# Waits between the GpSimd constant fills, and sequencer increments after grouped waits in the gather, normalize and statistics loops of a two-layer GNN kernel

A Trainium2 kernel in raw Bass, reviewed for correctness before it was run.

## The reference

~~~python
import numpy as np
import jax
import jax.numpy as jnp
def _softmax(x, axis=-1):
    return jax.nn.softmax(x, axis=axis)
def _gelu(x):
    return jax.nn.gelu(x, approximate=True)
def _silu(x):
    return jax.nn.silu(x)
def _sigmoid(x):
    return jax.nn.sigmoid(x)
def _layernorm(x, axis=-1, eps=1e-05):
    m = jnp.mean(x, axis=axis, keepdims=True)
    v = jnp.var(x, axis=axis, keepdims=True)
    return (x - m) / jnp.sqrt(v + eps)
def _scatter_add(tgt, idx, src, axis=0):
    return tgt.at[idx].add(src)
def _segment_sum(src, seg, n):
    return jax.ops.segment_sum(src, seg, n)
kernel_name = 'mk_gnn_resnorm_d2_gnn_r8_ebab64'
def setup_inputs(seed: int=0):
    np.random.seed(seed)
    _w = jnp.asarray
    def _rec_inputs():
        import jax
        import jax.numpy as jnp
        _gk = jax.random.key(seed)
        x = -0.0001006 + 1 * jax.random.normal(jax.random.fold_in(_gk, 1), (12500, 96), jnp.float32)
        src = jax.random.randint(jax.random.fold_in(_gk, 2), (200000,), 0, 12500, jnp.int32)
        dst = jax.random.randint(jax.random.fold_in(_gk, 3), (200000,), 0, 12500, jnp.int32)
        _o = jnp.argsort(dst, stable=True)
        src = src[_o]
        dst = dst[_o]
        edge_attr_17 = jax.random.uniform(jax.random.fold_in(_gk, 11), (200000, 17), jnp.float32, 0.0, 1)
        edge_attr_32 = 0.000196303 + 1.00016 * jax.random.normal(jax.random.fold_in(_gk, 12), (200000, 32), jnp.float32)
        return (x, src, dst, edge_attr_17, edge_attr_32)
    x, src, dst, edge_attr_17, edge_attr_32 = _rec_inputs()
    def _L0_gnn_setup():
        import jax, jax.numpy as jnp
        import numpy as np
        N_NODES = 6250
        N_EDGES = 100000
        IN_DIM = 96
        OUT_DIM = 96
        EDGE_DIM = 32
        BN_EPS = 1e-05
        key = jax.random.key(seed)
        ks = jax.random.split(key, 12)
        x = jax.random.normal(ks[0], (N_NODES, IN_DIM), dtype=jnp.float32)
        edge_index = jax.random.randint(ks[1], (2, N_EDGES), 0, N_NODES, dtype=jnp.int64)
        edge_attr = jax.random.normal(ks[2], (N_EDGES, EDGE_DIM), dtype=jnp.float32)
        We = jax.random.normal(ks[3], (EDGE_DIM, IN_DIM), dtype=jnp.float32) / np.sqrt(EDGE_DIM)
        be = jnp.zeros((IN_DIM,), dtype=jnp.float32)
        W1 = jax.random.normal(ks[4], (IN_DIM, OUT_DIM), dtype=jnp.float32) / np.sqrt(IN_DIM)
        b1 = jnp.zeros((OUT_DIM,), dtype=jnp.float32)
        W2 = jax.random.normal(ks[5], (OUT_DIM, OUT_DIM), dtype=jnp.float32) / np.sqrt(OUT_DIM)
        b2 = jnp.zeros((OUT_DIM,), dtype=jnp.float32)
        gamma = jnp.ones((OUT_DIM,), dtype=jnp.float32)
        beta = jnp.zeros((OUT_DIM,), dtype=jnp.float32)
        return {'x': x, 'edge_index': edge_index, 'edge_attr': edge_attr, 'We': We, 'be': be, 'W1': W1, 'b1': b1, 'W2': W2, 'b2': b2, 'gamma': gamma, 'beta': beta}
    _L0_gnn_all = _L0_gnn_setup()
    _L0_gnn_in = {k: v for k, v in _L0_gnn_all.items() if k in ('We', 'be', 'W1', 'b1', 'W2', 'b2', 'gamma', 'beta')}
    del _L0_gnn_all
    def _L1_gnn_setup():
        import jax, jax.numpy as jnp
        import numpy as np
        N = 6250
        E = 100000
        D = 96
        ED = 17
        key = jax.random.key(seed)
        ks = jax.random.split(key, 12)
        x = jax.random.normal(ks[0], (N, D), dtype=jnp.float32)
        edge_index = jax.random.randint(ks[1], (2, E), 0, N, dtype=jnp.int64)
        edge_attr = jax.random.uniform(ks[2], (E, ED), dtype=jnp.float32)
        s = 1.0 / np.sqrt(ED)
        W1 = jax.random.uniform(ks[3], (D, ED), jnp.float32, -s, s)
        b1 = jax.random.uniform(ks[4], (D,), jnp.float32, -s, s)
        s = 1.0 / np.sqrt(D)
        W2 = jax.random.uniform(ks[5], (D, D), jnp.float32, -s, s)
        b2 = jax.random.uniform(ks[6], (D,), jnp.float32, -s, s)
        Ws = jax.random.uniform(ks[7], (D, D), jnp.float32, -s, s)
        bs = jax.random.uniform(ks[8], (D,), jnp.float32, -s, s)
        Wn = jax.random.uniform(ks[9], (D, D), jnp.float32, -s, s)
        bn = jax.random.uniform(ks[10], (D,), jnp.float32, -s, s)
        return {'x': x, 'edge_index': edge_index, 'edge_attr': edge_attr, 'W1': W1, 'b1': b1, 'W2': W2, 'b2': b2, 'Ws': Ws, 'bs': bs, 'Wn': Wn, 'bn': bn}
    _L1_gnn_all = _L1_gnn_setup()
    _L1_gnn_in = {k: v for k, v in _L1_gnn_all.items() if k in ('W1', 'b1', 'W2', 'b2', 'Ws', 'bs', 'Wn', 'bn')}
    del _L1_gnn_all
    return {'x': x, 'src': src, 'dst': dst, 'edge_attr_17': edge_attr_17, 'edge_attr_32': edge_attr_32, 'L0_gnn_We': _L0_gnn_in['We'], 'L0_gnn_be': _L0_gnn_in['be'], 'L0_gnn_W1': _L0_gnn_in['W1'], 'L0_gnn_b1': _L0_gnn_in['b1'], 'L0_gnn_W2': _L0_gnn_in['W2'], 'L0_gnn_b2': _L0_gnn_in['b2'], 'L0_gnn_gamma': _L0_gnn_in['gamma'], 'L0_gnn_beta': _L0_gnn_in['beta'], 'L1_gnn_W1': _L1_gnn_in['W1'], 'L1_gnn_b1': _L1_gnn_in['b1'], 'L1_gnn_W2': _L1_gnn_in['W2'], 'L1_gnn_b2': _L1_gnn_in['b2'], 'L1_gnn_Ws': _L1_gnn_in['Ws'], 'L1_gnn_bs': _L1_gnn_in['bs'], 'L1_gnn_Wn': _L1_gnn_in['Wn'], 'L1_gnn_bn': _L1_gnn_in['bn']}
def reference(x, src, dst, edge_attr_17, edge_attr_32, L0_gnn_We, L0_gnn_be, L0_gnn_W1, L0_gnn_b1, L0_gnn_W2, L0_gnn_b2, L0_gnn_gamma, L0_gnn_beta, L1_gnn_W1, L1_gnn_b1, L1_gnn_W2, L1_gnn_b2, L1_gnn_Ws, L1_gnn_bs, L1_gnn_Wn, L1_gnn_bn):
    import jax
    import jax.numpy as jnp
    def _L0_gnn_ref(x, edge_index, edge_attr, We, be, W1, b1, W2, b2, gamma, beta):
        import jax, jax.numpy as jnp
        import numpy as np
        N_NODES = 6250
        N_EDGES = 100000
        IN_DIM = 96
        OUT_DIM = 96
        EDGE_DIM = 32
        BN_EPS = 1e-05
        src = edge_index[0]
        dst = edge_index[1]
        msg = jax.nn.relu(x[src] + edge_attr @ We + be)
        aggr = jax.ops.segment_sum(msg, dst, num_segments=x.shape[0])
        h = x + aggr
        h = jax.nn.relu(h @ W1 + b1) @ W2 + b2
        mean = jnp.mean(h, axis=0)
        var = jnp.mean(jnp.square(h - mean), axis=0)
        h = (h - mean) * jax.lax.rsqrt(var + BN_EPS) * gamma + beta
        return jax.nn.relu(h)
    def _L1_gnn_ref(x, edge_index, edge_attr, W1, b1, W2, b2, Ws, bs, Wn, bn):
        import jax, jax.numpy as jnp
        import numpy as np
        N = 6250
        E = 100000
        D = 96
        ED = 17
        src, dst = (edge_index[0], edge_index[1])
        h = jax.nn.relu(edge_attr @ W1.T + b1)
        w = h @ W2.T + b2
        msg = w * x[src]
        agg = jax.ops.segment_sum(msg, dst, num_segments=x.shape[0])
        return jax.nn.relu(x @ Ws.T + bs + agg @ Wn.T + bn)
    edge_index = jnp.stack([src, dst])
    x = _layernorm(x + _L0_gnn_ref(x, edge_index, edge_attr_32, L0_gnn_We, L0_gnn_be, L0_gnn_W1, L0_gnn_b1, L0_gnn_W2, L0_gnn_b2, L0_gnn_gamma, L0_gnn_beta), axis=-1)
    x = _layernorm(x + _L1_gnn_ref(x, edge_index, edge_attr_17, L1_gnn_W1, L1_gnn_b1, L1_gnn_W2, L1_gnn_b2, L1_gnn_Ws, L1_gnn_bs, L1_gnn_Wn, L1_gnn_bn), axis=-1)
    return x
_drawn_inputs = setup_inputs
def setup_inputs(seed=0):
    import zlib
    import numpy as np
    out = dict(_drawn_inputs(seed))
    spreads = {'L0_gnn_be': (0.0, 0.1),
     'L0_gnn_b1': (0.0, 0.8),
     'L0_gnn_b2': (0.0, 0.8),
     'L0_gnn_gamma': (1.0, 0.2),
     'L0_gnn_beta': (0.0, 0.1)}
    factors = {}
    for name, (base, spread) in spreads.items():
        noise = np.random.default_rng([zlib.crc32(name.encode()), seed]).standard_normal(out[name].shape)
        drawn = base * np.exp(spread * noise) if base else spread * noise
        out[name] = jnp.asarray(drawn.astype(out[name].dtype))
    for name, factor in factors.items():
        out[name] = (out[name] * factor).astype(out[name].dtype)
    return out
~~~

## The kernel before

This version failed with a data race:

~~~text
RaceCondition: Serialization hazard (Pool instruction with Q7 core 0 writing SBUF partitions 96-111 then Pool instruction with Q7 core 6 writing SBUF partitions 96-111): the earlier instruction is Pool instruction #15 and engine Pool is only synchronized with Pool instructions through #13 when the current instruction issues; two Q7 cores both reading, or both writing, the same 16 SBUF partitions at the same time can corrupt data and hang the Pool engine (seen on trn2 hardware). Make the Pool engine wait for the earlier instruction's completion before it issues the current one.
Earlier instruction:
I-760 :  PL Memset out=[dt.float32@hT_set+98304:[[1024, 1], [1, 1024]]] mode=Const constant=1065353216  update:S[consts_set]++1
Current instruction:
I-761 :  PL Memset out=[dt.float32@eps_c_set:[[1, 128], [1, 1]]] mode=Const constant=925353388  update:S[consts_set]++1
~~~

~~~python
import concourse.bass as bass
from concourse import mybir
from contextlib import ExitStack
def gnn_two_layers_kernel(
    nc: bass.Bass,
    x: bass.AP,
    src: bass.AP,
    dst: bass.AP,
    edge_attr_17: bass.AP,
    edge_attr_32: bass.AP,
    We: bass.AP,
    be: bass.AP,
    W1: bass.AP,
    b1: bass.AP,
    W2: bass.AP,
    b2: bass.AP,
    gamma: bass.AP,
    beta: bass.AP,
    V1T: bass.AP,
    c1: bass.AP,
    V2T: bass.AP,
    c2: bass.AP,
    WsT: bass.AP,
    bs: bass.AP,
    WnT: bass.AP,
    bn: bass.AP,
    out: bass.AP,
):
    f32 = mybir.dt.float32
    i32 = mybir.dt.int32
    u32 = mybir.dt.uint32
    ALU = mybir.AluOpType
    ACT = mybir.ActivationFunctionType
    AX = mybir.AxisListType
    ds = bass.ds
    P = 128
    N, D = x.shape
    E, F0 = edge_attr_32.shape
    F1 = edge_attr_17.shape[1]
    TILES = 8
    HALF = TILES // 2
    BLOCK = P * TILES
    BLOCKS = -(-E // BLOCK)
    RING = 4
    ROUNDS = BLOCKS // RING
    assert ROUNDS * RING == BLOCKS
    WINDOW = 96
    SHARED = (BLOCKS * BLOCK - E) // TILES
    EPS = 1e-5
    KN = 4
    PN = 125
    CHUNK = KN * PN
    CHUNKS = N // CHUNK
    CHUNK_ROUNDS = CHUNKS // RING
    assert CHUNKS * CHUNK == N and CHUNKS == CHUNK_ROUNDS * RING + 1
    SPLIT = 112
    BLK_A = P
    BLK_B = BLOCKS - BLK_A
    ea_rows = [edge_attr_32.rearrange("(r j) f -> r (j f)", j=TILES),
               edge_attr_17.rearrange("(r j) f -> r (j f)", j=TILES)]
    EA_LAST = E // TILES - P
    x1 = nc.dram_tensor("x1_rows", (N, D), f32).ap()
    def rows_of(table):
        return table.rearrange("(q k) f -> q (k f)", k=KN)
    ctx = ExitStack()
    with ctx:
        def sb(name, shape, dt=f32):
            return ctx.enter_context(nc.sbuf_tensor(name, shape, dt))
        def sem(name):
            return ctx.enter_context(nc.semaphore(name))
        ident = sb("ident", [P, P])
        ones = sb("ones", [P, P])
        iota_row = sb("iota_row", [P, WINDOW])
        We_diag = sb("We_diag", [P, HALF * D])
        be_row = sb("be_row", [P, HALF * D])
        pick0 = sb("pick0", [P, P])
        W1_s = sb("W1_s", [D, D])
        W2_s = sb("W2_s", [D, D])
        V1_pad = sb("V1_pad", [HALF * F1, HALF, D])
        V2_s = sb("V2_s", [D + 1, D])
        Ws_s = sb("Ws_s", [D, D])
        Wn_s = sb("Wn_s", [D, D])
        cols = sb("cols", [D, 8])
        b1_c, b2_c, gamma_c, beta_c, c1_c, bs_c, bn_c = (cols[:, n:n + 1] for n in range(7))
        eps_c = sb("eps_c", [P, 1])
        bias_out = sb("bias_out", [D, 1])
        scale_bn = sb("scale_bn", [D, 1])
        shift_bn = sb("shift_bn", [D, 1])
        bn_tmp = sb("bn_tmp", [D, 2])
        srcA = sb("srcA", [BLK_A, BLOCK], i32)
        srcB = sb("srcB", [BLK_B, BLOCK], i32)
        dstA = sb("dstA", [BLK_A, BLOCK], i32)
        dstB = sb("dstB", [BLK_B, BLOCK], i32)
        rowsf = sb("rowsf", [P, 4, BLOCK])
        reach = sb("reach", [P, 2, 2])
        reach_i = sb("reach_i", [P, 2, 2], i32)
        meta = sb("meta", [1, 2 * BLOCKS], i32)
        diag_lo = sb("diag_lo", [P, 2, P])
        lo_all = sb("lo_all", [P, BLOCKS])
        src_all = sb("src_all", [P, (BLOCKS + RING) * TILES], i32)
        rel_all = sb("rel_all", [P, BLOCKS * TILES])
        aggA = sb("aggA", [D, N + WINDOW])
        aggB = sb("aggB", [D, N + WINDOW])
        idx = sb("idx", [P, RING, TILES], i32)
        g = sb("g", [P, RING, TILES * D])
        ea = sb("ea", [P, RING, TILES * F0])
        eaT = sb("eaT", [P, 2, 2 * P])
        hT = sb("hT", [D + 1, BLOCK])
        rel = sb("rel", [P, TILES])
        rel_far = sb("rel_far", [P, TILES])
        onehot = sb("onehot", [P, TILES, WINDOW])
        xr = sb("xr", [PN, RING, KN * D])
        hid = sb("hid", [D, 2, CHUNK])
        bnst = sb("bnst", [D, CHUNKS * 6])
        bnmv = sb("bnmv", [D, 2])
        z = sb("z", [D, 2, KN * PN])
        y = sb("y", [PN, 2, KN * D])
        yn = sb("yn", [PN, 2, KN * D])
        lnst = sb("lnst", [PN, 2, KN * 6])
        lnmv = sb("lnmv", [PN, 2, KN, 2])
        lnsd = sb("lnsd", [PN, 2, KN])
        lnrs = sb("lnrs", [PN, 2, KN])
        lnnb = sb("lnnb", [PN, 2, KN])
        bank = [ctx.enter_context(nc.psum_tensor(f"bank{n}", [P, 512], f32)) for n in range(8)]
        ps_eaT = bank[0:2]
        ps_xT = bank[0:2]
        ps_feat = bank[2:4]
        ps_h = bank[4:6]
        ps_agg = bank[6]
        ps_hid, ps_h2 = bank[0:2], bank[2:4]
        ps_row = bank[4:6]
        idx_rows_in = [sem(f"idx_rows_in{n}") for n in range(4)]
        weights_in = sem("weights_in")
        meta_in = sem("meta_in")
        consts_set = sem("consts_set")
        pads_set = sem("pads_set")
        tables_zeroed = sem("tables_zeroed")
        rows_cast = sem("rows_cast")
        reach_set = sem("reach_set")
        diag_set = sem("diag_set")
        idx_turned = sem("idx_turned")
        idx_taken = sem("idx_taken")
        bias_set = sem("bias_set")
        ea_in = [sem(f"ea_in{n}") for n in range(RING)]
        rows_in = [sem(f"rows_in{n}") for n in range(RING)]
        idx_ready = sem("idx_ready")
        eaT_made = sem("eaT_made")
        eaT_ready = sem("eaT_ready")
        h_made = sem("h_made")
        hT_ready = sem("hT_ready")
        feat_made = sem("feat_made")
        joined = sem("joined")
        msg_ready = sem("msg_ready")
        rel_set = sem("rel_set")
        onehot_ready = sem("onehot_ready")
        agg_made = sem("agg_made")
        agg_added = sem("agg_added")
        far_rel_set = sem("far_rel_set")
        far_onehot = sem("far_onehot")
        far_made = sem("far_made")
        far_added = sem("far_added")
        xr_in = [sem(f"xr_in{n}") for n in range(RING)]
        xT_made = sem("xT_made")
        xT_ready = sem("xT_ready")
        hid_made = sem("hid_made")
        hid_ready = sem("hid_ready")
        h2_made = sem("h2_made")
        h2_ready = sem("h2_ready")
        stats_ready = sem("stats_ready")
        bn_step = sem("bn_step")
        mix_made = sem("mix_made")
        z_ready = sem("z_ready")
        row_made = sem("row_made")
        y_ready = sem("y_ready")
        lnst_ready = sem("lnst_ready")
        lnmv_ready = sem("lnmv_ready")
        lnsd_ready = sem("lnsd_ready")
        lnrs_ready = sem("lnrs_ready")
        lnnb_ready = sem("lnnb_ready")
        yn_ready = sem("yn_ready")
        stored = [sem(f"stored{n}") for n in range(2)]
        WEIGHT_DMAS = 3 * HALF + 4 + 2 + 7
        STORES = [32 * (CHUNKS // 2 + 1), 32 * (CHUNKS // 2)]
        IDX_GROUPS = [(n, j0) for n in range(4) for j0 in (0, HALF)]
        def each_block(eng, layer, body, at_round=None):
            with eng.Fori(0, ROUNDS) as t:
                facts = at_round(t) if at_round else None
                for u in range(RING):
                    body(t * RING + u, u, t * RING + (u + layer * BLOCKS), t + layer * ROUNDS, facts)
        def each_chunk(eng, body):
            for u in range(RING):
                body(u, u)
            with eng.Fori(1, CHUNK_ROUNDS) as t:
                for u in range(RING):
                    body(t * RING + u, u)
            body(CHUNKS - 1, 0)
        def first(c):
            return isinstance(c, int) and c < 2
        def chunk_reuse(eng, semaphore, c, phase):
            if not first(c):
                eng.wait_ge(semaphore, c + (phase * CHUNKS - 1))
            elif phase:
                eng.wait_ge(semaphore, phase * CHUNKS)
        def xr_wait(eng, c, u, use):
            before = use * (CHUNK_ROUNDS + (u == 0))
            if isinstance(c, int):
                eng.wait_ge(xr_in[u], 32 * (c // RING + 1 + before))
            else:
                eng.wait_ge(xr_in[u], (c - u) * (32 // RING) + 32 * (1 + before))
        def reach_regs(eng):
            regs = [eng.alloc_register(f"reach{n}") for n in range(2 * RING)]
            def at_round(t):
                eng.load(regs, meta[0:1, ds(t * (2 * RING), 2 * RING)])
                vals = [eng.snap(r, min_val=0, max_val=N - 1) for r in regs]
                return [(vals[2 * u], vals[2 * u + 1]) for u in range(RING)]
            return at_round
        block = ctx.enter_context(nc.Block())
        @block.sync
        def _(sp):
            def load_chunk(rows, c, u):
                sp.dma_start(xr[0:SPLIT, u, :], rows[ds(c * PN, SPLIT), :]).then_inc(xr_in[u], 16)
                sp.dma_start(xr[SPLIT:PN, u, :], rows[ds(c * PN + SPLIT, PN - SPLIT), :]).then_inc(xr_in[u], 16)
            def load_to_turn(table, phase):
                rows = rows_of(table)
                def body(c, u):
                    if not (isinstance(c, int) and c < RING):
                        sp.wait_ge(xT_made, c + (phase * CHUNKS - RING + 1))
                    elif phase:
                        sp.wait_ge(y_ready, phase * CHUNKS)
                    load_chunk(rows, c, u)
                each_chunk(sp, body)
            def load_to_add_and_store(table, target, phase):
                rows, to = rows_of(table), rows_of(target)
                def load(c, u):
                    sp.wait_ge(y_ready, c + (phase * CHUNKS - RING + 1))
                    load_chunk(rows, c, u)
                def store(c, u):
                    v = u % 2
                    sp.wait_ge(yn_ready, c + (phase * CHUNKS + 1))
                    sp.dma_start(to[ds(c * PN, SPLIT), :], yn[0:SPLIT, v, :]).then_inc(stored[v], 16)
                    sp.dma_start(to[ds(c * PN + SPLIT, PN - SPLIT), :], yn[SPLIT:PN, v, :]).then_inc(stored[v], 16)
                sp.wait_ge(xT_made, (phase + 1) * CHUNKS)
                for c in range(RING):
                    load_chunk(rows, c, c)
                with sp.Fori(0, CHUNK_ROUNDS - 1) as t:
                    for u in range(RING):
                        store(t * RING + u, u)
                        load(t * RING + (u + RING), u)
                for c in range(CHUNKS - RING - 1, CHUNKS):
                    store(c, c % RING)
                    if c + RING < CHUNKS:
                        load(c + RING, (c + RING) % RING)
            def load_edges(layer, F):
                def load(start, u, s):
                    sp.wait_ge(eaT_made, s + 1)
                    sp.dma_start(ea[:, u, 0:TILES * F], ea_rows[layer][ds(start, P), :]).then_inc(ea_in[u], 16)
                with sp.Fori(0, ROUNDS - 1) as t:
                    for u in range(RING):
                        load(t * (RING * P) + u * P, u, t * RING + (u + layer * BLOCKS))
                for u in range(RING):
                    b = BLOCKS - RING + u
                    load(EA_LAST if b == BLOCKS - 1 else b * P, u, b + layer * BLOCKS)
            full = (BLOCKS - 1 - BLK_A) // 16 * 16
            for n, (a, tA, tB) in enumerate([(src, srcA, srcB), (dst, dstA, dstB)]):
                v = a[0:(BLOCKS - 1) * BLOCK].rearrange("(b e) -> b e", e=BLOCK)
                sp.dma_start(tA[:, :], v[0:BLK_A, :]).then_inc(idx_rows_in[2 * n], 16)
                sp.dma_start(tB[0:full, :], v[BLK_A:BLK_A + full, :]).then_inc(idx_rows_in[2 * n + 1], 16)
                sp.dma_start(tB[full:BLK_B - 1, :], v[BLK_A + full:BLOCKS - 1, :]).then_inc(idx_rows_in[2 * n + 1], 16)
                sp.dma_start(tB[BLK_B - 1:BLK_B, :],
                             a[E - BLOCK:E].rearrange("(b e) -> b e", e=BLOCK)).then_inc(idx_rows_in[2 * n + 1], 16)
            sp.wait_ge(pads_set, 3)
            for k in range(HALF):
                sp.dma_start(We_diag[k * F0:(k + 1) * F0, k * D:(k + 1) * D], We[:, :]).then_inc(weights_in, 16)
                sp.dma_start(be_row[0:1, k * D:(k + 1) * D], be.rearrange("(o d) -> o d", o=1)).then_inc(weights_in, 16)
                sp.dma_start(V1_pad[k * F1:(k + 1) * F1, k, :], V1T[:, :]).then_inc(weights_in, 16)
            for tile, w in ((W1_s, W1), (W2_s, W2), (Ws_s, WsT), (Wn_s, WnT)):
                sp.dma_start(tile[:, :], w[:, :]).then_inc(weights_in, 16)
            sp.dma_start(V2_s[0:D, :], V2T[:, :]).then_inc(weights_in, 16)
            sp.dma_start(V2_s[D:D + 1, :], c2.rearrange("(o d) -> o d", o=1)).then_inc(weights_in, 16)
            for tile, w in ((b1_c, b1), (b2_c, b2), (gamma_c, gamma), (beta_c, beta), (c1_c, c1), (bs_c, bs), (bn_c, bn)):
                sp.dma_start(tile, w.rearrange("(d o) -> d o", o=1)).then_inc(weights_in, 16)
            sp.wait_ge(reach_set, 6)
            sp.dma_start(meta[0:1, 0:2 * BLK_A].rearrange("o (b t) -> o b t", t=2),
                         reach_i[0:BLK_A, 0, :]).then_inc(meta_in, 16)
            sp.dma_start(meta[0:1, 2 * BLK_A:].rearrange("o (b t) -> o b t", t=2),
                         reach_i[0:BLK_B, 1, :]).then_inc(meta_in, 16)
            load_to_turn(x, 0)
            load_edges(0, F0)
            load_to_add_and_store(x, x1, 0)
            for v in range(2):
                sp.wait_ge(stored[v], STORES[v])
            load_to_turn(x1, 1)
            load_edges(1, F1)
            load_to_add_and_store(x1, out, 1)
            for v in range(2):
                sp.wait_ge(stored[v], 2 * STORES[v])
        @block.gpsimd
        def _(pool):
            nc.gpsimd.memset(ident[:, :], 0.0).then_inc(consts_set, 1)
            pool.wait_ge(consts_set, 1)
            nc.gpsimd.affine_select(out=ident[:, :], in_=ident[:, :], compare_op=ALU.not_equal, fill=1.0,
                                    base=0, pattern=[[-1, P]], channel_multiplier=1).then_inc(consts_set, 1)
            nc.gpsimd.memset(We_diag[:, :], 0.0).then_inc(pads_set, 1)
            nc.gpsimd.memset(be_row[:, :], 0.0).then_inc(pads_set, 1)
            nc.gpsimd.memset(V1_pad[:, :, :], 0.0).then_inc(pads_set, 1)
            nc.gpsimd.iota(iota_row[:, :], pattern=[[1, WINDOW]], base=0, channel_multiplier=0,
                           allow_small_or_imprecise_dtypes=True).then_inc(consts_set, 1)
            nc.gpsimd.memset(ones[:, :], 1.0).then_inc(consts_set, 1)
            nc.gpsimd.memset(pick0[:, :], 0.0).then_inc(consts_set, 1)
            pool.wait_ge(consts_set, 5)
            nc.gpsimd.memset(pick0[0:1, :], 1.0).then_inc(consts_set, 1)
            nc.gpsimd.memset(hT[D:D + 1, :], 1.0).then_inc(consts_set, 1)
            nc.gpsimd.memset(eps_c[:, :], EPS).then_inc(consts_set, 1)
            def gather(layer, table):
                def body(b, u, s, uses, _):
                    pool.wait_ge(idx_ready, s + 1)
                    pool.wait_ge(agg_made, s + 1)
                    for j in range(TILES):
                        nc.gpsimd.indirect_dma_start(
                            out=g[:, u, j * D:(j + 1) * D], out_offset=None, in_=table[:, :],
                            in_offset=bass.IndirectOffsetOnAxis(ap=idx[:, u, j:j + 1].bitcast(u32), axis=0),
                        ).then_inc(rows_in[u], 16)
                each_block(pool, layer, body)
            def normalize(phase):
                def body(c, u):
                    v = u % 2
                    pool.wait_ge(lnnb_ready, c + (phase * CHUNKS + 1))
                    if not first(c):
                        if isinstance(c, int):
                            pool.wait_ge(stored[v], 32 * (c // 2) + phase * STORES[v])
                        else:
                            pool.wait_ge(stored[v], (c - v) * 16 + phase * STORES[v])
                    elif phase:
                        pool.wait_ge(stored[v], phase * STORES[v])
                    for k in range(KN):
                        last = nc.gpsimd.tensor_scalar(yn[:, v, k * D:(k + 1) * D], y[:, v, k * D:(k + 1) * D],
                                                       lnrs[:, v, k:k + 1], lnnb[:, v, k:k + 1], ALU.mult, ALU.add)
                    last.then_inc(yn_ready, 1)
                each_chunk(pool, body)
            gather(0, x)
            normalize(0)
            for v in range(2):
                pool.wait_ge(stored[v], STORES[v])
            gather(1, x1)
            normalize(1)
        @block.tensor
        def _(pe):
            for q in (eaT_made, eaT_ready, h_made, hT_ready, feat_made, joined, msg_ready, rel_set,
                      onehot_ready, agg_made, agg_added):
                pe.sem_inc(q, RING)
            pe.wait_ge(consts_set, 2)
            for q, (n, j0) in enumerate(IDX_GROUPS):
                nb = BLK_B if n % 2 else BLK_A
                pe.wait_ge(rows_cast, n + 1)
                if q >= 6:
                    pe.wait_ge(idx_taken, q - 5)
                for k in range(HALF):
                    last = nc.tensor.transpose(bank[2 + q % 6][:, k * P:k * P + nb],
                                               rowsf[0:nb, n, :].rearrange("b (p j) -> b j p", j=TILES)[:, j0 + k, :],
                                               ident[0:nb, 0:nb])
                last.then_inc(idx_turned, 1)
            pe.wait_ge(diag_set, 2)
            pe.wait_ge(consts_set, 8)
            pe.wait_ge(idx_taken, 3)
            nc.tensor.matmul(bank[4][:, 0:BLK_A], ones[:, :], diag_lo[:, 0, :], start=True, stop=True)
            nc.tensor.matmul(bank[4][:, BLK_A:BLOCKS], ones[0:BLK_B, :], diag_lo[0:BLK_B, 1, 0:BLK_B],
                             start=True, stop=True).then_inc(idx_turned, 1)
            def turn_rows(phase):
                def body(c, u):
                    v = u % 2
                    xr_wait(pe, c, u, 2 * phase)
                    chunk_reuse(pe, xT_ready, c, phase)
                    for k in range(KN):
                        last = nc.tensor.transpose(ps_xT[v][0:D, k * PN:(k + 1) * PN],
                                                   xr[:, u, k * D:(k + 1) * D], ident[0:PN, 0:PN])
                    last.then_inc(xT_made, 1)
                each_chunk(pe, body)
            turn_rows(0)
            pe.wait_ge(weights_in, 16 * WEIGHT_DMAS)
            pe.wait_ge(meta_in, 32)
            pe.wait_ge(idx_taken, 2 * len(IDX_GROUPS) // 2 + 1)
            pe.wait_ge(xT_ready, CHUNKS)
            at_round = reach_regs(pe)
            far_count = pe.alloc_register("far_count")
            pe.reg_mov(far_count, 0)
            def turn_edges(u, s, uses, F):
                pe.wait_ge(ea_in[u], uses * 16 + 16)
                pe.wait_ge(eaT_ready, s + (RING - 1))
                rows = HALF * F
                for h in range(2):
                    last = nc.tensor.transpose(ps_eaT[u % 2][0:rows, h * P:(h + 1) * P],
                                               ea[:, u, h * rows:(h + 1) * rows], ident[:, :])
                last.then_inc(eaT_made, 1)
            def aggregate(u, s, lo, hi):
                def window():
                    for j in range(TILES):
                        last = nc.tensor.matmul(ps_agg[0:D, 0:WINDOW], g[:, u, j * D:(j + 1) * D], onehot[:, j, :],
                                                start=(j == 0), stop=(j == TILES - 1))
                    return last
                with pe.If(hi >= lo + WINDOW):
                    with pe.Fori(lo + WINDOW, hi + 1, WINDOW) as w:
                        pe.reg_add(far_count, far_count, 1)
                        pe.wait_ge(far_onehot, pe.snap(far_count, min_val=1))
                        window().then_inc(far_made, 1)
                pe.wait_ge(onehot_ready, s + (RING + 1))
                window().then_inc(agg_made, 1)
            def edges0(b, u, s, uses, reach_of):
                turn_edges(u, s, uses, F0)
                pe.wait_ge(eaT_ready, s + (RING + 1))
                for h in range(2):
                    pe.wait_ge(joined, s * 2 + (RING + h - 1))
                    nc.tensor.matmul(ps_feat[h][:, 0:HALF * D], pick0[:, :], be_row[:, :], start=True, stop=False)
                    nc.tensor.matmul(ps_feat[h][:, 0:HALF * D], eaT[:, u % 2, h * P:(h + 1) * P], We_diag[:, :],
                                     start=False, stop=True).then_inc(feat_made, 1)
                pe.wait_ge(msg_ready, s + (RING + 1))
                aggregate(u, s, *reach_of[u])
            def edges1(b, u, s, uses, reach_of):
                turn_edges(u, s, uses, F1)
                pe.wait_ge(eaT_ready, s + (RING + 1))
                for h in range(2):
                    pe.wait_ge(hT_ready, b * 2 + (RING + h - 1))
                    for k in range(HALF):
                        last = nc.tensor.matmul(ps_h[h][0:D, k * P:(k + 1) * P], V1_pad[:, k, :],
                                                eaT[0:HALF * F1, u % 2, h * P:(h + 1) * P], start=True, stop=True)
                    last.then_inc(h_made, 1)
                for h in range(2):
                    pe.wait_ge(hT_ready, b * 2 + (RING + h + 1))
                    pe.wait_ge(joined, s * 2 + (RING + h - 1))
                    for k in range(HALF):
                        j = h * HALF + k
                        last = nc.tensor.matmul(ps_feat[h][:, k * D:(k + 1) * D], hT[:, j * P:(j + 1) * P], V2_s[:, :],
                                                start=True, stop=True)
                    last.then_inc(feat_made, 1)
                pe.wait_ge(joined, s * 2 + (RING + 2))
                aggregate(u, s, *reach_of[u])
            each_block(pe, 0, edges0, at_round)
            pe.wait_ge(agg_added, RING + BLOCKS)
            def second(c, v):
                pe.wait_ge(hid_ready, c + 1)
                if not first(c):
                    pe.wait_ge(h2_ready, c - 1)
                nc.tensor.matmul(ps_h2[v][0:D, 0:CHUNK], W2_s[:, :], hid[:, v, :], start=True, stop=True).then_inc(h2_made, 1)
            def mlp(c, u):
                v = u % 2
                chunk_reuse(pe, hid_ready, c, 0)
                nc.tensor.matmul(ps_hid[v][0:D, 0:CHUNK], W1_s[:, :], aggA[:, ds(c * CHUNK, CHUNK)],
                                 start=True, stop=True).then_inc(hid_made, 1)
                if not (isinstance(c, int) and c == 0):
                    second(c - 1, 1 - v)
            each_chunk(pe, mlp)
            second(CHUNKS - 1, 0)
            def turn_back(c, u, phase):
                v = u % 2
                pe.wait_ge(z_ready, c + (phase * CHUNKS + 1))
                chunk_reuse(pe, y_ready, c, phase)
                for k in range(KN):
                    last = nc.tensor.transpose(ps_row[v][0:PN, k * D:(k + 1) * D], z[:, v, k * PN:(k + 1) * PN],
                                               ident[0:D, 0:D])
                last.then_inc(row_made, 1)
            each_chunk(pe, lambda c, u: turn_back(c, u, 0))
            turn_rows(1)
            pe.wait_ge(xT_ready, 2 * CHUNKS)
            each_block(pe, 1, edges1, at_round)
            pe.wait_ge(agg_added, RING + 2 * BLOCKS)
            def mix(c, u):
                v = u % 2
                if not first(c):
                    pe.wait_ge(z_ready, c + (CHUNKS - 1))
                cols_ = ds(c * CHUNK, CHUNK)
                nc.tensor.matmul(ps_h2[v][0:D, 0:CHUNK], Wn_s[:, :], aggB[:, cols_], start=True, stop=False)
                nc.tensor.matmul(ps_h2[v][0:D, 0:CHUNK], Ws_s[:, :], aggA[:, cols_], start=False, stop=True).then_inc(mix_made, 1)
                if not (isinstance(c, int) and c == 0):
                    turn_back(c - 1, (u - 1) % RING, 1)
            each_chunk(pe, mix)
            turn_back(CHUNKS - 1, 0, 1)
        @block.scalar
        def _(act):
            def turn_rows(phase):
                def body(c, u):
                    act.wait_ge(xT_made, c + (phase * CHUNKS + 1))
                    nc.scalar.copy(aggA[:, ds(c * CHUNK, CHUNK)].rearrange("d (p k) -> d k p", k=KN),
                                   ps_xT[u % 2][0:D, 0:CHUNK].rearrange("d (k p) -> d k p", k=KN)).then_inc(xT_ready, 1)
                each_chunk(act, body)
            def edge_features(u, s, rows, read_by, read_count):
                act.wait_ge(eaT_made, s + (RING + 1))
                act.wait_ge(read_by, read_count)
                nc.scalar.copy(eaT[0:rows, u % 2, :], ps_eaT[u % 2][0:rows, 0:2 * P]).then_inc(eaT_ready, 1)
            def edges0(b, u, s, uses, _):
                edge_features(u, s, HALF * F0, feat_made, s * 2 + (RING - 2))
                act.wait_ge(joined, s * 2 + (RING + 2))
                nc.scalar.activation(g[:, u, :], g[:, u, :], ACT.Relu).then_inc(msg_ready, 1)
            def edges1(b, u, s, uses, _):
                edge_features(u, s, HALF * F1, h_made, b * 2 + (RING - 2))
                for h in range(2):
                    act.wait_ge(h_made, b * 2 + (RING + h + 1))
                    act.wait_ge(feat_made, s * 2 + (RING + h - 1))
                    nc.scalar.activation(hT[0:D, h * HALF * P:(h + 1) * HALF * P], ps_h[h][0:D, :], ACT.Relu,
                                         bias=c1_c).then_inc(hT_ready, 1)
            def normalize_roots(c, v, phase):
                act.wait_ge(lnmv_ready, c + (phase * CHUNKS + 1))
                nc.scalar.activation(lnsd[:, v, :], lnmv[:, v, :, 1], ACT.Sqrt, bias=eps_c[0:PN, :]).then_inc(lnsd_ready, 1)
            act.wait_ge(consts_set, 8)
            turn_rows(0)
            act.wait_ge(weights_in, 16 * WEIGHT_DMAS)
            each_block(act, 0, edges0)
            def mlp(c, u):
                v = u % 2
                act.wait_ge(hid_made, c + 1)
                if not first(c):
                    act.wait_ge(h2_made, c - 1)
                nc.scalar.activation(hid[:, v, :], ps_hid[v][0:D, 0:CHUNK], ACT.Relu, bias=b1_c).then_inc(hid_ready, 1)
            each_chunk(act, mlp)
            act.wait_ge(bn_step, 1)
            nc.scalar.activation(bn_tmp[:, 0:1], bnmv[:, 1:2], ACT.Sqrt, bias=eps_c[0:D, :]).then_inc(bn_step, 1)
            act.wait_ge(bn_step, 6)
            def rows0(c, u):
                v = u % 2
                chunk_reuse(act, row_made, c, 0)
                nc.scalar.activation(z[:, v, :].rearrange("d (k p) -> d k p", k=KN),
                                     aggA[:, ds(c * CHUNK, CHUNK)].rearrange("d (p k) -> d k p", k=KN),
                                     ACT.Relu, bias=shift_bn[:, :], scale=scale_bn[:, :]).then_inc(z_ready, 1)
                if not (isinstance(c, int) and c == 0):
                    normalize_roots(c - 1, 1 - v, 0)
            each_chunk(act, rows0)
            normalize_roots(CHUNKS - 1, 0, 0)
            turn_rows(1)
            each_block(act, 1, edges1)
            def rows1(c, u):
                v = u % 2
                act.wait_ge(mix_made, c + 1)
                chunk_reuse(act, row_made, c, 1)
                nc.scalar.activation(z[:, v, :].rearrange("d (k p) -> d k p", k=KN),
                                     ps_h2[v][0:D, 0:CHUNK].rearrange("d (p k) -> d k p", k=KN),
                                     ACT.Relu, bias=bias_out[:, :]).then_inc(z_ready, 1)
                if not (isinstance(c, int) and c == 0):
                    normalize_roots(c - 1, 1 - v, 1)
            each_chunk(act, rows1)
            normalize_roots(CHUNKS - 1, 0, 1)
        @block.vector
        def _(dve):
            src_v = src_all[:, :].rearrange("p (b j) -> p b j", j=TILES)
            rel_v = rel_all[:, :].rearrange("p (b j) -> p b j", j=TILES)
            raw = [srcA, srcB, dstA, dstB]
            for n in range(4):
                nb = BLK_B if n % 2 else BLK_A
                dve.wait_ge(idx_rows_in[n], 48 if n % 2 else 16)
                nc.vector.tensor_copy(rowsf[0:nb, n, :], raw[n][:, :]).then_inc(rows_cast, 1)
                if n == 1:
                    for q in range(4):
                        m, j0 = IDX_GROUPS[q]
                        b0, nb = (BLK_A, BLK_B) if m % 2 else (0, BLK_A)
                        dve.wait_ge(idx_turned, q + 1)
                        nc.vector.tensor_copy(src_v[:, b0:b0 + nb, j0:j0 + HALF],
                                              bank[2 + q % 6][:, :].rearrange("p (j b) -> p b j", j=HALF)[:, 0:nb, :]
                                              ).then_inc(idx_taken, 1)
                    dve.wait_ge(idx_taken, 4)
                    for u in range(RING):
                        nc.vector.tensor_copy(idx[:, u, :], src_v[:, u, :]).then_inc(idx_ready, 1)
                    nc.vector.tensor_copy(src_v[:, BLOCKS:BLOCKS + RING, :], src_v[:, 0:RING, :]).then_inc(idx_taken, 1)
            for a, nb in ((0, BLK_A), (1, BLK_B)):
                dve.wait_ge(rows_cast, 3 + a)
                for t, op in ((0, ALU.min), (1, ALU.max)):
                    nc.vector.tensor_reduce(reach[0:nb, a, t:t + 1], rowsf[0:nb, 2 + a, :], axis=AX.X, op=op).then_inc(reach_set, 1)
            dve.wait_ge(reach_set, 4)
            dve.wait_ge(consts_set, 2)
            for a, nb in ((0, BLK_A), (1, BLK_B)):
                nc.vector.tensor_copy(reach_i[0:nb, a, :], reach[0:nb, a, :]).then_inc(reach_set, 1)
                nc.vector.tensor_scalar(diag_lo[0:nb, a, 0:nb], ident[0:nb, 0:nb], reach[0:nb, a, 0:1], None,
                                        ALU.mult).then_inc(diag_set, 1)
            dve.wait_ge(idx_turned, len(IDX_GROUPS) + 1)
            nc.vector.tensor_copy(lo_all[:, :], bank[4][:, 0:BLOCKS]).then_inc(diag_set, 1)
            dve.wait_ge(diag_set, 3)
            for q in range(4, 8):
                m, j0 = IDX_GROUPS[q]
                b0, nb = (BLK_A, BLK_B) if m % 2 else (0, BLK_A)
                for k in range(HALF):
                    last = nc.vector.tensor_tensor(rel_v[:, b0:b0 + nb, j0 + k], bank[2 + q % 6][:, k * P:k * P + nb],
                                                   lo_all[:, b0:b0 + nb], ALU.subtract)
                last.then_inc(idx_taken, 1)
            dve.wait_ge(idx_taken, 9)
            nc.vector.memset(rel_v[0:SHARED, BLOCKS - 1, :], -1.0).then_inc(tables_zeroed, 1)
            nc.vector.memset(aggA[:, N:], 0.0).then_inc(tables_zeroed, 1)
            nc.vector.memset(aggB[:, :], 0.0).then_inc(tables_zeroed, 1)
            dve.wait_ge(weights_in, 16 * WEIGHT_DMAS)
            nc.vector.tensor_tensor(bias_out[:, :], bs_c, bn_c, ALU.add).then_inc(bias_set, 1)
            dve.wait_ge(consts_set, 8)
            dve.wait_ge(tables_zeroed, 3)
            dve.wait_ge(meta_in, 32)
            dve.wait_ge(xT_ready, CHUNKS)
            at_round = reach_regs(dve)
            far_count = dve.alloc_register("far_count")
            dve.reg_mov(far_count, 0)
            def edges(layer, op):
                agg = (aggA, aggB)[layer]
                def build_onehot(of):
                    for j in range(TILES):
                        last = nc.vector.tensor_scalar(onehot[:, j, :], iota_row[:, :], of[:, j:j + 1], None, ALU.is_equal)
                    return last
                def add_window(start):
                    return nc.vector.tensor_tensor(agg[:, ds(start, WINDOW)], ps_agg[0:D, 0:WINDOW],
                                                   agg[:, ds(start, WINDOW)], ALU.add)
                def body(b, u, s, uses, reach_of):
                    lo, hi = reach_of[u]
                    nc.vector.tensor_copy(rel[:, :], rel_all[:, ds(b * TILES, TILES)]).then_inc(rel_set, 1)
                    nc.vector.tensor_copy(rel_far[:, :], rel_all[:, ds(b * TILES, TILES)]).then_inc(rel_set, 1)
                    dve.wait_ge(rows_in[u], uses * (16 * TILES) + 16 * TILES)
                    for h in range(2):
                        half = g[:, u, h * HALF * D:(h + 1) * HALF * D]
                        dve.wait_ge(feat_made, s * 2 + (RING + h + 1))
                        nc.vector.tensor_tensor(half, ps_feat[h][:, 0:HALF * D], half, op).then_inc(joined, 1)
                    nc.vector.tensor_copy(idx[:, u, :], src_all[:, ds((b + RING) * TILES, TILES)]).then_inc(idx_ready, 1)
                    dve.wait_ge(rel_set, s * 2 + (RING + 2))
                    with dve.If(hi >= lo + WINDOW):
                        with dve.Fori(lo + WINDOW, hi + 1, WINDOW) as w:
                            dve.reg_add(far_count, far_count, 1)
                            n = dve.snap(far_count, min_val=1)
                            nc.vector.tensor_scalar(rel_far[:, :], rel_far[:, :], -float(WINDOW), None,
                                                    ALU.add).then_inc(far_rel_set, 1)
                            dve.wait_ge(far_rel_set, n)
                            build_onehot(rel_far).then_inc(far_onehot, 1)
                            dve.wait_ge(far_made, n)
                            add_window(w).then_inc(far_added, 1)
                            dve.wait_ge(far_added, n)
                    build_onehot(rel).then_inc(onehot_ready, 1)
                    dve.wait_ge(agg_made, s + (RING + 1))
                    add_window(lo).then_inc(agg_added, 1)
                    dve.wait_ge(agg_added, s + (RING + 1))
                each_block(dve, layer, body, at_round)
            edges(0, ALU.add)
            def mlp(c, u):
                v = u % 2
                chunk = aggA[:, ds(c * CHUNK, CHUNK)]
                dve.wait_ge(h2_made, c + 1)
                nc.vector.tensor_scalar(chunk, ps_h2[v][0:D, 0:CHUNK], b2_c, None, ALU.add).then_inc(h2_ready, 1)
                dve.wait_ge(h2_ready, c + 1)
                nc.vector.bn_stats(bnst[:, ds(c * 6, 6)], chunk).then_inc(stats_ready, 1)
            each_chunk(dve, mlp)
            dve.wait_ge(stats_ready, CHUNKS)
            nc.vector.bn_aggr(bnmv[:, :], bnst[:, :]).then_inc(bn_step, 1)
            dve.wait_ge(bn_step, 2)
            nc.vector.reciprocal(bn_tmp[:, 1:2], bn_tmp[:, 0:1]).then_inc(bn_step, 1)
            dve.wait_ge(bn_step, 3)
            nc.vector.tensor_tensor(scale_bn[:, :], bn_tmp[:, 1:2], gamma_c, ALU.mult).then_inc(bn_step, 1)
            dve.wait_ge(bn_step, 4)
            nc.vector.scalar_tensor_tensor(out=shift_bn[:, :], in0=bnmv[:, 0:1], scalar=-1.0, in1=scale_bn[:, :],
                                           op0=ALU.mult, op1=ALU.mult).then_inc(bn_step, 1)
            dve.wait_ge(bn_step, 5)
            nc.vector.tensor_tensor(shift_bn[:, :], shift_bn[:, :], beta_c, ALU.add).then_inc(bn_step, 1)
            def normalize(phase):
                def stats(c, u):
                    v = u % 2
                    dve.wait_ge(row_made, c + (phase * CHUNKS + 1))
                    xr_wait(dve, c, u, 2 * phase + 1)
                    chunk_reuse(dve, yn_ready, c, phase)
                    nc.vector.tensor_tensor(y[:, v, :], ps_row[v][0:PN, 0:KN * D], xr[:, u, :], ALU.add).then_inc(y_ready, 1)
                    dve.wait_ge(y_ready, c + (phase * CHUNKS + 1))
                    for k in range(KN):
                        last = nc.vector.bn_stats(lnst[:, v, 6 * k:6 * k + 6], y[:, v, k * D:(k + 1) * D])
                    last.then_inc(lnst_ready, 1)
                    dve.wait_ge(lnst_ready, c + (phase * CHUNKS + 1))
                    chunk_reuse(dve, lnsd_ready, c, phase)
                    for k in range(KN):
                        last = nc.vector.bn_aggr(lnmv[:, v, k, :], lnst[:, v, 6 * k:6 * k + 6])
                    last.then_inc(lnmv_ready, 1)
                def factors(c, v):
                    dve.wait_ge(lnsd_ready, c + (phase * CHUNKS + 1))
                    nc.vector.reciprocal(lnrs[:, v, :], lnsd[:, v, :]).then_inc(lnrs_ready, 1)
                    dve.wait_ge(lnrs_ready, c + (phase * CHUNKS + 1))
                    nc.vector.scalar_tensor_tensor(out=lnnb[:, v, :], in0=lnmv[:, v, :, 0], scalar=-1.0, in1=lnrs[:, v, :],
                                                   op0=ALU.mult, op1=ALU.mult).then_inc(lnnb_ready, 1)
                def body(c, u):
                    stats(c, u)
                    if not (isinstance(c, int) and c == 0):
                        factors(c - 1, 1 - u % 2)
                each_chunk(dve, body)
                factors(CHUNKS - 1, 0)
            normalize(0)
            edges(1, ALU.mult)
            normalize(1)
_INS = ['x', 'src', 'dst', 'edge_attr_17', 'edge_attr_32', 'L0_gnn_We', 'L0_gnn_be', 'L0_gnn_W1', 'L0_gnn_b1',
        'L0_gnn_W2', 'L0_gnn_b2', 'L0_gnn_gamma', 'L0_gnn_beta', 'L1_gnn_W1', 'L1_gnn_b1', 'L1_gnn_W2', 'L1_gnn_b2',
        'L1_gnn_Ws', 'L1_gnn_bs', 'L1_gnn_Wn', 'L1_gnn_bn']
_TRANSPOSED = ('L1_gnn_W1', 'L1_gnn_W2', 'L1_gnn_Ws', 'L1_gnn_Wn')
_OUTS = [((12500, 96), 'float32')]
def kernel(**inputs):
    import numpy as _np
    import concourse.bacc as _bacc
    from concourse import mybir as _mybir
    from concourse.bass_utils import run_bass_kernel_spmd as _run
    nc = _bacc.Bacc("TRN2", target_bir_lowering=False, num_devices=1)
    arrays, args = {}, []
    for name in _INS:
        a = _np.asarray(inputs[name])
        a = _np.ascontiguousarray(a.T if name in _TRANSPOSED else a)
        arrays[f"in_{name}_dram"] = a
        args.append(nc.dram_tensor(f"in_{name}_dram", a.shape, _mybir.dt.from_np(a.dtype), kind="ExternalInput").ap())
    for i, (shape, dtype) in enumerate(_OUTS):
        dt = _mybir.dt.from_np(_np.dtype(dtype))
        args.append(nc.dram_tensor(f"out_{i}_dram", shape, dt, kind="ExternalOutput").ap())
    gnn_two_layers_kernel(nc, *args)
    r = _run(nc, [arrays], core_ids=[0])
    got = tuple(r.results[0][f"out_{i}_dram"] for i in range(len(_OUTS)))
    return got[0]
~~~

## The change

The change orders the last three GpSimd fills (`pick0[0:1, :]`, the ones row of `hT`, and `eps_c`) one after another by waiting on `consts_set`. This keeps two Q7 cores from writing the same group of 16 partitions at once. It also gives the GpSimd gather and normalize loops, and the VectorE LayerNorm statistics, a sequencer-only increment after their group of waits, so the waits are finished before the run of instructions behind them is issued. The arithmetic, buffers and data flow stay as they were.

~~~diff
--- before.py
+++ after.py
@@ -140,8 +140,10 @@
         diag_set = sem("diag_set")
         idx_turned = sem("idx_turned")
         idx_taken = sem("idx_taken")
         bias_set = sem("bias_set")
+        pool_waited = sem("pool_waited")
+        dve_waited = sem("dve_waited")
         ea_in = [sem(f"ea_in{n}") for n in range(RING)]
         rows_in = [sem(f"rows_in{n}") for n in range(RING)]
         idx_ready = sem("idx_ready")
         eaT_made = sem("eaT_made")
@@ -308,14 +310,17 @@
             nc.gpsimd.memset(ones[:, :], 1.0).then_inc(consts_set, 1)
             nc.gpsimd.memset(pick0[:, :], 0.0).then_inc(consts_set, 1)
             pool.wait_ge(consts_set, 5)
             nc.gpsimd.memset(pick0[0:1, :], 1.0).then_inc(consts_set, 1)
+            pool.wait_ge(consts_set, 6)
             nc.gpsimd.memset(hT[D:D + 1, :], 1.0).then_inc(consts_set, 1)
+            pool.wait_ge(consts_set, 7)
             nc.gpsimd.memset(eps_c[:, :], EPS).then_inc(consts_set, 1)
             def gather(layer, table):
                 def body(b, u, s, uses, _):
                     pool.wait_ge(idx_ready, s + 1)
                     pool.wait_ge(agg_made, s + 1)
+                    pool.sem_inc(pool_waited, 1)
                     for j in range(TILES):
                         nc.gpsimd.indirect_dma_start(
                             out=g[:, u, j * D:(j + 1) * D], out_offset=None, in_=table[:, :],
                             in_offset=bass.IndirectOffsetOnAxis(ap=idx[:, u, j:j + 1].bitcast(u32), axis=0),
@@ -331,8 +336,9 @@
                         else:
                             pool.wait_ge(stored[v], (c - v) * 16 + phase * STORES[v])
                     elif phase:
                         pool.wait_ge(stored[v], phase * STORES[v])
+                    pool.sem_inc(pool_waited, 1)
                     for k in range(KN):
                         last = nc.gpsimd.tensor_scalar(yn[:, v, k * D:(k + 1) * D], y[:, v, k * D:(k + 1) * D],
                                                        lnrs[:, v, k:k + 1], lnnb[:, v, k:k + 1], ALU.mult, ALU.add)
                     last.then_inc(yn_ready, 1)
@@ -658,8 +664,9 @@
                         last = nc.vector.bn_stats(lnst[:, v, 6 * k:6 * k + 6], y[:, v, k * D:(k + 1) * D])
                     last.then_inc(lnst_ready, 1)
                     dve.wait_ge(lnst_ready, c + (phase * CHUNKS + 1))
                     chunk_reuse(dve, lnsd_ready, c, phase)
+                    dve.sem_inc(dve_waited, 1)
                     for k in range(KN):
                         last = nc.vector.bn_aggr(lnmv[:, v, k, :], lnst[:, v, 6 * k:6 * k + 6])
                     last.then_inc(lnmv_ready, 1)
                 def factors(c, v):
~~~

## The check

The check is the build for the chip, then a run in the instruction-level simulator with its race detector on. The run must end, and the outputs must be finite and agree with the reference within bounds. The ways it can end:

A. it passes
B. a data race: two accesses to the same memory (SBUF, PSUM or DRAM) that nothing orders, a PSUM bank conflict among them
C. a semaphore race: a wait that different increments can meet, or an increment or clear that is not ordered with a wait and can change what the wait sees
D. deadlock or hang: instructions wait on each other for ever, whether the build finds the cycle, the simulator stops, or the run times out
E. NaN or inf turns up in an output or on the way
F. wrong values: finite, but they differ from the reference by more than the check allows
G. a read of memory that was never written or still holds another tile's data, or an access out of bounds
H. the build refuses the kernel: no space, an operand or instruction that the hardware rules do not allow, or a check of the builder such as low-precision accumulation
I. the chip stops the program with an error

## The review, before the run

**Pool fills (the reported race).** `consts_set` counts ident 1, affine_select 2, iota 3, ones 4, pick0 5, `pick0[0:1]` 6, `hT` 7, `eps_c` 8. Only Pool increments it. `pool.wait_ge(consts_set, 6)` and `(consts_set, 7)` therefore need every earlier counted fill. When `eps_c` issues, the `hT` fill (core 0 on partitions 96–111) is complete, so core 6 no longer meets it. The `hT` fill against the full-height `pick0` fill is covered by the wait for 5. The remaining fills start at partition 0, so each core keeps its own partitions. The total is still 8, which matches the `consts_set, 8` waits on PE, ACT and DVE.

**Pool, later phases.**
- Nothing waits for `eps_c` before the first gather. The fill and the `idx` column that the gather reads both start at partition 0, so each core keeps its own partitions and no two cores read or write the same ones together.
- gather(0) to normalize(0) is ordered through `rows_in`, DVE and `lnnb_ready`.
- normalize(0) to gather(1) is ordered by the waits on `stored[v]`.
- The four `tensor_scalar` share a start partition.

**New semaphores.** `pool_waited` reaches 2·196 + 2·25 = 442 and `dve_waited` reaches 50. Neither is waited on, so they cannot block or be met wrongly. `bias_set` was already increment-only. About 65 semaphores are in use, against the 256 on the core, of which some are reserved. A sequencer increment behind the waits removes no order.

**Edge loops.**
- `g`: `agg_made >= s+1` with the pre-increment of 4 means block s−4 was aggregated.
- `idx`: rewritten only after `rows_in[u]` is full. Layer 1's first four blocks use the wrapped copy at `BLOCKS:BLOCKS + RING`.
- `ea`: `eaT_made >= s+1` frees block s−4.
- `eaT`: `feat_made >= 2s+2`, or `h_made >= 2b+2` in layer 1, frees block s−2.
- `onehot` and `ps_agg`: DVE waits `agg_made` or `far_made` before rebuilding, and `agg_added` before the next overlapping window.
- Pre-increments: the other engines' first increments follow PE work, directly or through `xT_ready`, so these counts cannot be met without them.

**PSUM banks.**
- Index groups 6 and 7 return to banks 2 and 3 after `idx_taken` 1 and 2. Bank 4 is reused after `idx_taken` 3.
- `ps_feat[h]` waits for `joined`; `ps_h[h]` waits for `hT_ready`.
- Layer 1's `ps_h` after `ps_row` is covered because SP waits `y_ready` 25 before loading `x1`, and PE waits on those loads.
- `mix` after `ps_feat` is covered by `agg_added`.

**Chunk loops.** There are 25 chunks: 4 static, 5 rounds of 4, then chunk 24. `xr_in[0]` gets 7 loads per use and the others 6, as `xr_wait` assumes. `STORES` is 416 and 384, matching 13 and 12 chunks. For `lnmv`, `lnsd_ready >= c−1` covers ACT's read of chunk c−2. DVE stats(c) needs factors(c−2), already issued in body(c−1), so no cycle forms. SP's store(c) needs factors(c) in body(c+1), whose row chunk is already loaded.

**DRAM.** `x1` is read by SP and Pool only after both `stored` totals.

**Shapes and coverage.** There are 196 blocks in 49 rounds. The last block overlaps by 704 edges, which is 88 partitions, and `rel` is set to −1 there. `weights_in` has 12+4+2+7 = 25 transfers. `srcB` is filled as 64+3+1 = 68 rows. The `aggA` tail and all of `aggB` are zeroed. Layer 1 reads only the 68 rows of `eaT` it writes.

**Numerics.** Everything is fp32, and indices up to 12500 are exact. The batch norm scale and shift, the fused biases and the far-window loop match the reference.

**Least trusted place.** The Pool stream around the gathers deserves the least trust. The earlier run stopped at the fills, so a detector rule about Q7 cores and descriptor generation could still show up there. The code gives no concrete pair that nothing orders.

Chances: A 70%, B 12%, C 4%, D 5%, E 1%, F 3%, G 1%, H 3%, I 1%.

Forecast: A

## The result

The version passed the check.

## Why

**The reported pair.** The earlier version stopped with two Pool fills on the same partitions: Q7 core 0 on partitions 96–111 for `hT[D:D + 1, :]`, and core 6 on 96–111 for `eps_c`. The message says that Pool was synchronized only through #13, while the `hT` fill was #15. That agrees with `pool.wait_ge(consts_set, 5)` being the last wait before them.

A fill that starts at partition 96 gives its first 16 partitions to core 0. A full-height fill gives those same partitions to core 6. Program order does not help, because each core runs ahead on its own; the GPSIMD engine page of the Trainium skill says that consecutive Pool instructions are no barrier between cores.

**Why the new waits close it.** `consts_set` is incremented only by Pool: `ident` 1, `affine_select` 2, `iota_row` 3, `ones` 4, `pick0` 5, `pick0[0:1, :]` 6, `hT` 7, `eps_c` 8. A value of 7 before `eps_c` therefore needs the `hT` fill to be complete.
- A wait for 6 there would have been met without the `hT` fill, and the same pair would be left.
- A wait for 8 there would wait on the fill behind it, and Pool would stop for ever.
- Both slips: not run.

The wait for 6 before the `hT` fill does not touch the reported pair. Both fills involved are core 0's, and the earlier message names `eps_c`, not the `hT` fill, as the current instruction. It looks redundant; a version without it is not run. The three `pads_set` fills are not counted in `consts_set`, but they stand before the counted `iota_row`, `ones` and `pick0` fills in each core's queue.

**The new increments.** `pool.sem_inc(pool_waited, 1)` runs 2·196 + 2·25 = 442 times, and `dve.sem_inc(dve_waited, 1)` runs 50 times. No line waits on either semaphore, so their values can neither leave a wait unmet nor let one through early. They stand behind the waits and remove none.

**Reuse in the edge loops.** `pe.sem_inc(q, RING)` starts the counts at 4.
- `pool.wait_ge(agg_made, s + 1)` then means that blocks up to s−4 are aggregated before `g[:, u]` is gathered over. One more in the pre-increment would let the gather overwrite a block still being multiplied; not run.
- `feat_made` at `s * 2 + (RING - 2)` frees the `eaT` half of block s−2.
- `idx[:, u, :]` is rewritten only after `rows_in[u]` shows all eight gathers landed.

**Reuse in the chunk loops.** The 25 chunks give `xr_in[0]` seven loads per use and the other slots six, which the `(u == 0)` term in `xr_wait` supplies. The stores total 32·13 and 32·12, as `STORES` says. `gather(1, x1)` and the second `load_to_turn` both wait for those totals, so `x1` is complete before it is read.

**What is not settled.** The fills and the increments were changed together, and the earlier run stopped at the fills. No run shows whether the increments were needed, in the simulator or elsewhere. The pass covers one build and one run.

## On a chip

No run on a chip is shown. The pass does not measure the chip's `Sqrt` error on the normalization roots: the ScalarE page gives that function a loose table budget, though its error measured on inputs in [1,2) is far inside it. The purpose of the two increment-only semaphores on a chip rests on nothing shown.

## The review in hindsight

The forecast was right. The deciding step was the count of `consts_set` fill by fill: because "Only Pool increments it", a value of 7 before `eps_c` issues can be reached only with the `hT` fill done, which is the order that the earlier message found missing. The second useful step was noticing that neither `pool_waited` nor `dve_waited` is waited on, so the added increments could not create a deadlock or a semaphore race.

Two links were left short. The review named the wait for 6 beside the wait for 7 without saying that it separates two fills both done by core 0, so it is not what ends the race. It also covered the three fills on `pads_set` only by "The remaining fills start at partition 0". That does not order them against the `hT` fill, which starts at 96. What does is that each core takes its queue in order, and `consts_set` 5 includes fills behind them.

The place named as least trusted, Q7 cores during descriptor generation for the gathers, was a general worry with no pair behind it. The run reported nothing there.

## What to carry to other kernels

On GpSimd, compare the start partitions of instructions that have no completion wait between them, neighbours first: one that starts at partition 96 puts a different Q7 core on those partitions than a full-height one does. Order such a pair with an explicit drain, or with a wait on the completion of the first one or of a counted fill behind it in the same queue; for a wait, number every increment of that semaphore to see that the waited value includes that completion and does not include the waiter itself. When an edit adds increments, first look for a wait on them; with none they can neither meet a wait nor leave one unmet, and a sequencer increment would not signal the completion of compute still in flight on its engine anyway, as the PSUM page of the Trainium skill explains for a trailing nop.
